# A change to a kernel

A Trainium2 kernel in raw Bass. Each change is traced through the code before it is run; then its result is given, and at the end why.

## The inputs

From the reference program:

~~~python
kernel_name = 'mk_flamingo_gated_d1_seqx_r8_4a3878'
~~~

The reference program's inputs, by name, type and shape:

~~~text
x: float32 [16, 128, 128]
ctx_1024: float32 [16, 128, 128]
g_xattn: float32 [1]
g_ffn: float32 [1]
L0_xattn_Wq: float32 [128, 128]
L0_xattn_bq: float32 [128]
L0_xattn_Wk: float32 [128, 128]
L0_xattn_bk: float32 [128]
L0_xattn_Wv: float32 [128, 128]
L0_xattn_bv: float32 [128]
L0_xattn_Wo: float32 [128, 128]
L0_xattn_bo: float32 [128]
L0_ffn_gate_w: float32 [128, 8]
L0_ffn_gate_b: float32 [8]
L0_ffn_w1: float32 [8, 128, 512]
L0_ffn_b1: float32 [8, 512]
L0_ffn_w2: float32 [8, 512, 128]
L0_ffn_b2: float32 [8, 128]
~~~

## The kernel

This version passes the check below. Parts that the changes do not touch are left out, as marked.

~~~python
import numpy as np
import concourse.bass as bass
from concourse import mybir
from contextlib import ExitStack
SEQS, QLEN, D = 16, 128, 128
HEADS, HD = 16, 8
EXPERTS, HID = 8, 512
TOKENS = SEQS * QLEN
P = 128
CHUNK = 4
CT = CHUNK * QLEN
CHUNKS = SEQS // CHUNK
PAIRS = HEADS // 2
TERMS = 6
STACK = 2 * TERMS * HD
NPART = 3
VW = HD + 1
HC = HID // P
CAP = TOKENS + P
TILES = TOKENS // P + EXPERTS - 1
RW = 2 * D + 1
WROW = HID + HC * D + HC
EPS = 1e-5
Q_TERM = [0, 0, 0, 1, 1, 2]
K_TERM = [0, 1, 2, 0, 1, 0]
def build(nc, io):
    fp32, bf16 = mybir.dt.float32, mybir.dt.bfloat16
    i32, u32 = mybir.dt.int32, mybir.dt.uint32
    ALU, ACT, AX = mybir.AluOpType, mybir.ActivationFunctionType, mybir.AxisListType
    ds = bass.ds
    parts_dram = {n: nc.dram_tensor(f"{n}_parts_dram", [2, NPART, HD * PAIRS, TOKENS], bf16, kind="Internal").ap()
                  for n in "kq"}
    rows_dram = nc.dram_tensor("rows_dram", [EXPERTS * CAP + P, RW], fp32, kind="Internal").ap()
    with ExitStack() as ctx:
        def sb(name, shape, dt=fp32):
            return ctx.enter_context(nc.sbuf_tensor(name, shape, dt))
        def sem(name):
            return ctx.enter_context(nc.semaphore(name))
# ... lines 39 to 43 left out
        gates = sb("gates", [P, 2])
        identb = sb("identb", [P, P], bf16)
        before = sb("before", [P, P], bf16)
        onesb = sb("onesb", [P, P], bf16)
        eights = sb("eights", [P, EXPERTS])
        region = sb("region", [P, EXPERTS])
        upto = sb("upto", [P, EXPERTS, EXPERTS])
        tiles_no = sb("tiles_no", [P, TILES])
        token_no = sb("token_no", [P, SEQS], i32)
        spare = sb("spare", [P, RW])
# ... lines 54 to 60 left out
        eps = sb("eps", [P, 1])
        xn = sb("xn", [P, CHUNK, D])
        xnT = sb("xnT", [P, CT])
        proj = {n: sb(f"{n}_proj", [P, CT]) for n in "kq"}
        rest = sb("rest", [P, CT])
        part = {n: sb(f"{n}_part", [P, NPART, CT], bf16) for n in "kq"}
        qst = sb("qst", [STACK + 2, PAIRS, 2, TOKENS], bf16)
        kst = sb("kst", [STACK + 2, PAIRS, TOKENS], bf16)
        vall = sb("vall", [P, SEQS, HEADS, VW])
        vcur = [sb(f"vcur{u}", [P, HEADS, VW]) for u in range(2)]
        smax = [sb(f"smax{u}", [P, HEADS]) for u in range(2)]
        nmax = [sb(f"nmax{u}", [P, 2, HEADS], bf16) for u in range(2)]
        nmaxT = [sb(f"nmaxT{u}", [2 * HEADS, P], bf16) for u in range(2)]
# ... lines 74 to 92 left out
        ntiles, ends, adjust = (sb(n, [P, EXPERTS]) for n in ("ntiles", "ends", "adjust"))
        tab8 = sb("tab8", [P, EXPERTS, EXPERTS])
        past = sb("past", [P, TILES, EXPERTS])
        past2 = sb("past2", [P, TILES, EXPERTS])
        tile_e, tile_r = sb("tile_e", [P, TILES]), sb("tile_r", [P, TILES])
        tab = sb("tab", [1, 2 * TILES + EXPERTS], i32)
        R = 3
        wexp = [sb(f"wexp{u}", [P, WROW]) for u in range(R)]
        b2x = [sb(f"b2x{u}", [P, D]) for u in range(R)]
        rows = [sb(f"rows{u}", [P, RW]) for u in range(R)]
        rowsT = [sb(f"rowsT{u}", [P, P]) for u in range(R)]
        hidT = [sb(f"hidT{u}", [P, HC, P]) for u in range(R)]
        yb = sb("yb", [P, D])
        result = [x[:, u, :] for u in range(R)]
        bank = [ctx.enter_context(nc.psum_tensor(f"bank{i}", [P, CT], fp32)) for i in range(8)]
        s_w = sem("weights_loaded")
        s_xin = sem("x_loaded")
        s_cin = sem("ctx_loaded")
        s_gates = sem("gates_ready")
        s_zero = sem("stack_zeroed")
# ... lines 113 to 128 left out
        s_s1 = sem("score_quarters_ready")
# ... lines 130 to 134 left out
        s_s2 = sem("shifted_quarters_ready")
# ... lines 136 to 156 left out
        s_rank = sem("ranks_ready")
        s_routed = sem("routed_rows_ready")
        s_scat = sem("routed_rows_scattered")
        s_tab = sem("tile_table_ready")
        s_pad = sem("pads_stored")
        s_tile = [sem(f"tile_loaded_{u}") for u in range(R)]
        s_tt = sem("rows_transposed")
        s_ttc = sem("rowsT_ready")
        s_up = sem("hidden_ready")
        s_ra = sem("relu_by_act")
        s_rv = sem("relu_by_dve")
        s_down = sem("expert_out_ready")
        s_yb = sem("biased_out_ready")
        s_res = sem("result_ready")
        s_out = [sem(f"result_stored_{u}") for u in range(R)]
        class Order:
            def __init__(self, eng):
                self.eng, self.n, self.base = eng, 0, 0
            def after(self, ins):
                self.n += 1
                ins.then_inc(s_chain, 1)
                self.eng.wait_ge(s_chain, self.base + self.n)
            def loop(self, i, length, since):
                self.base, self.n = since + i * length, 0
        def wait(eng, s, value):
            if not (isinstance(value, int) and value <= 0):
                eng.wait_ge(s, value)
        class Item:
            def __init__(self, n, lag, ring, i=None):
                if i is None:
                    self.no = n - lag
                    self.u, self.lap = self.no % ring, self.no // ring
                else:
                    k = n - lag
                    self.no, self.u, self.lap = ring * i + k, k % ring, i + k // ring
        def pipeline(eng, items, first, ring, one_step):
            def straight(n):
                one_step(lambda lag: Item(n, lag, ring) if 0 <= n - lag < items else None)
            for n in range(first):
                straight(n)
            with eng.Fori(0, (items - first) // ring) as i:
                for k in range(ring):
                    one_step(lambda lag: Item(first + k, lag, ring, i))
            for n in range(items, items + first):
                straight(n)
        LAG_MT, LAG_S2, LAG_PV, LAG_OUT = 1, 2, 3, 4
        LAG_UP, LAG_DOWN = 1, 2
        QUARTERS = 4
        def attention(eng, one_step):
            pipeline(eng, SEQS, LAG_OUT, 2, one_step)
        def experts(eng, one_step):
            pipeline(eng, TILES, LAG_DOWN + R, R, one_step)
        def tok(b):
            return ds(b * QLEN, QLEN)
        WEIGHTS = (("wq", wq), ("wk", wk), ("wv", wv), ("wo", wo), ("ident", ident), ("bq", bq), ("bk", bk),
                   ("identb", identb), ("before", before), ("gate_w", gate_w), ("eights", eights),
                   ("region", region), ("tiles_no", tiles_no), ("token_no", token_no), ("spare", spare))
        ROWS = (("bv", bv), ("bo", bo), ("gate_b", gate_b))
        ALL_W = 16 * (len(WEIGHTS) + 1 + len(ROWS) + 2)
        LOADS = 2 * (TERMS + 3)
        block = ctx.enter_context(nc.Block())
        @block.sync
        def _(sp):
            for c in range(CHUNKS):
                wait(sp, s_xin, 16 * c)
                sp.dma_start(x[:, CHUNK * c:CHUNK * (c + 1), :], io["x"][:, CHUNK * c:CHUNK * (c + 1), :]).then_inc(s_xin, 16)
                if c == 0:
                    for name, dst in WEIGHTS[:9]:
                        sp.dma_start(dst[:, :], io[name]).then_inc(s_w, 16)
            for c in range(CHUNKS):
                cols = ds(c * CT, CT)
                for n in "kq":
                    sp.wait_ge(s_part[n], c + 1)
                    for hp in range(2):
                        sp.dma_start(parts_dram[n][hp, :, :, cols].rearrange("s p t -> p s t"),
                                     part[n][64 * hp:64 * (hp + 1), :, :]).then_inc(s_store[n], 16)
                    sp.wait_ge(s_store[n], 32 * (c + 1))
                    if n == "q":
                        sp.wait_ge(s_zero, c + 1)
                    for hp in range(2):
                        src = parts_dram[n][hp].rearrange("s (d g) t -> (s d) g t", g=PAIRS)
                        row = hp * TERMS * HD
                        if n == "k":
                            for s0, parts in ((0, 3), (3, 2), (5, 1)):
                                sp.dma_start(kst[row + s0 * HD:row + (s0 + parts) * HD, :, cols],
                                             src[0:parts * HD, :, cols]).then_inc(s_stack, 16)
                        else:
                            for s, k in enumerate(Q_TERM):
                                sp.dma_start(qst[row + s * HD:row + (s + 1) * HD, :, hp, cols],
                                             src[k * HD:(k + 1) * HD, :, cols]).then_inc(s_stack, 16)
                sp.wait_ge(s_stack, 16 * LOADS * (c + 1))
                sp.sem_inc(s_seq, CHUNK)
            def one_step(item):
                if m := item(LAG_MT):
                    sp.wait_ge(s_mtc, m.no + 1)
                    sp.dma_start(qst[STACK:STACK + 2, :, :, tok(m.no)].rearrange("s g h t -> s (g h) t"),
                                 nmaxT[m.u][:, :]).then_inc(s_mrow[m.u], 16)
            attention(sp, one_step)
            sp.wait_ge(s_tab, 1)
            for e in range(EXPERTS):
                first = sp.value_load(tab[0:1, 2 * TILES + e:2 * TILES + e + 1], min_val=0, max_val=EXPERTS * CAP)
                sp.dma_start(rows_dram[ds(first, P), :], spare[:, :]).then_inc(s_pad, 16)
            sp.wait_ge(s_pad, 16 * EXPERTS)
            sp.wait_ge(s_spare, 16)
            sp.wait_ge(s_scat, 16 * SEQS)
            def load(item):
                if t := item(0):
                    e = sp.value_load(tab[0:1, ds(t.no, 1)], min_val=0, max_val=EXPERTS - 1)
                    first = sp.value_load(tab[0:1, ds(t.no + TILES, 1)], min_val=0, max_val=EXPERTS * CAP)
                    wait(sp, s_out[t.u], 16 * t.lap)
                    sp.dma_start(rows[t.u][:, :], rows_dram[ds(first, P), :]).then_inc(s_tile[t.u], 16)
                    sp.dma_start(wexp[t.u][:, :], io["wexp"][ds(e * P, P), :]).then_inc(s_tile[t.u], 16)
                    sp.dma_start(b2x[t.u][:, :], io["b2"][ds(e, 1), :].to_broadcast([P, D])).then_inc(s_tile[t.u], 16)
            experts(sp, load)
        @block.gpsimd
        def _(pool):
            u32z = qst[0:STACK, :, :, :].bitcast(u32)
            for c in range(CHUNKS):
                nc.gpsimd.memset(u32z[:, :, :, c * CT // 2:(c + 1) * CT // 2], 0).then_inc(s_zero, 1)
            pool.wait_ge(s_w, ALL_W)
            pool.dma_start(rows_dram[EXPERTS * CAP:EXPERTS * CAP + P, :], spare[:, :]).then_inc(s_spare, 16)
            for c in range(CHUNKS):
                pool.wait_ge(s_routed, c + 1)
                for t in range(CHUNK):
                    pool.indirect_dma_start(rows_dram, bass.IndirectOffsetOnAxis(ap=rowpos[:, t:t + 1], axis=0),
                                            routed[:, t, :], None).then_inc(s_scat, 16)
            for t in range(TILES):
                pool.wait_ge(s_res, t + 1)
                pool.indirect_dma_start(io["out"], bass.IndirectOffsetOnAxis(
                    ap=rows[t % R][:, 2 * D:RW].bitcast(u32), axis=0), result[t % R], None,
                    bounds_check=TOKENS - 1, oob_is_err=False).then_inc(s_out[t % R], 16)
            for u in range(R):
                pool.wait_ge(s_out[u], 16 * len(range(u, TILES, R)))
        @block.scalar
        def _(act):
            act.dma_start(ctxT[:, :], io["ctxT"]).then_inc(s_cin, 16)
            for name, dst in WEIGHTS[9:]:
                act.dma_start(dst[:, :], io[name]).then_inc(s_w, 16)
            act.dma_start(upto[:, :, :].rearrange("p a b -> p (a b)"), io["upto"]).then_inc(s_w, 16)
            for name, dst in ROWS:
                act.dma_start(dst[:, :], io[name].to_broadcast([P, dst.shape[1]])).then_inc(s_w, 16)
            for k, name in enumerate(("g_xattn", "g_ffn")):
                act.dma_start(gate_in[:, k:k + 1], io[name].to_broadcast([P, 1])).then_inc(s_w, 16)
            act.wait_ge(s_w, ALL_W)
            nc.scalar.activation(gates[:, :], gate_in[:, :], ACT.Tanh).then_inc(s_gates, 1)
            act.wait_ge(s_ones, 1)
            with act.Fori(0, CHUNKS) as c:
                act.wait_ge(s_var, c + 1)
                nc.scalar.activation(std[:, :], mv[:, :, 1], ACT.Sqrt, bias=eps[:, :]).then_inc(s_std, 1)
                act.wait_ge(s_xt, c + 1)
                act.wait_ge(s_proj["q"], c)
                nc.scalar.activation(xnT[:, :], bank[0][:, :], ACT.Copy).then_inc(s_xtc, 1)
                for n, b_, bias in (("k", 1, bk), ("q", 2, bq)):
                    act.wait_ge(s_proj[n], c + 1)
# ... lines 311 to 314 left out
            def one_step(item):
                if m := item(LAG_MT):
                    act.wait_ge(s_mt, m.no + 1)
                    wait(act, s_mrow[m.u], 16 * m.lap)
                    nc.scalar.activation(nmaxT[m.u][:, :], bank[6][0:2 * HEADS, 0:P // 2].bitcast(bf16), ACT.Copy)\
                      .then_inc(s_mtc, 1)
                for h in range(2):
                    if s := item(LAG_S2):
                        if h == 0:
                            wait(act, s_pv, s.no - 1)
                        for t in (2 * h, 2 * h + 1):
                            act.wait_ge(s_s2, QUARTERS * s.no + t + 1)
                            nc.scalar.activation(probs[s.u][:, 4 * t:4 * t + 4, :].rearrange("p h q -> p (h q)"),
                                                 bank[2 + t % 2][:, :], ACT.Exp, scale=HD ** -0.5).then_inc(s_exp, 1)
                    if h == 0 and (o := item(LAG_OUT)):
                        act.wait_ge(s_ht, o.no + 1)
                        wait(act, s_wo, o.no)
                        nc.scalar.activation(headsT[:, :], bank[6][:, 128:256], ACT.Copy).then_inc(s_htc, 1)
                if v := item(LAG_PV):
                    act.wait_ge(s_pv, v.no + 1)
                    wait(act, s_ott, v.no - 1)
                    nc.scalar.activation(oT[v.u][:, :], bank[4][:, :], ACT.Copy).then_inc(s_ot, 1)
            attention(act, one_step)
            act.wait_ge(s_var2, 1)
            nc.scalar.activation(std2[:, :], mv2[:, :, 1], ACT.Sqrt, bias=eps[:, :]).then_inc(s_std2, 1)
            with act.Fori(0, CHUNKS) as c:
                act.wait_ge(s_rxt, c + 1)
                act.wait_ge(s_gate, c)
                nc.scalar.activation(xnT[:, :], bank[0][:, :], ACT.Copy).then_inc(s_rxtc, 1)
                act.wait_ge(s_shift, c + 1)
                nc.scalar.activation(escore[:, :, :].rearrange("p t e -> p (t e)"),
                                     logit[:, :, :].rearrange("p t e -> p (t e)"), ACT.Exp).then_inc(s_gexp, 1)
            def expert_step(item):
                if t := item(0):
                    act.wait_ge(s_tt, t.no + 1)
                    wait(act, s_up, t.no - R + 1)
                    nc.scalar.activation(rowsT[t.u][:, :], bank[0][:, 0:P], ACT.Copy).then_inc(s_ttc, 1)
                if k := item(LAG_UP):
                    act.wait_ge(s_up, k.no + 1)
                    wait(act, s_down, k.no - R + 1)
                    for c in range(2):
                        bias = wexp[k.u][:, HID + HC * D + c:HID + HC * D + c + 1]
                        ins = nc.scalar.activation(hidT[k.u][:, c, :], bank[1 + k.u][:, c * P:(c + 1) * P], ACT.Relu,
                                                   bias=bias)
                    ins.then_inc(s_ra, 1)
            experts(act, expert_step)
        @block.vector
        def _(dve):
            order = Order(dve)
            V = nc.vector
# ... lines 365 to 372 left out
            L_PREP = 6
            for c in range(CHUNKS):
# ... lines 375 to 389 left out
                for n in "kq":
# ... lines 391 to 396 left out
                    order.after(V.tensor_copy(part[n][:, 1, :], rest[:, :]))
                    V.tensor_tensor(part[n][:, 2, :], rest[:, :], part[n][:, 1, :], ALU.subtract).then_inc(s_part[n], 1)
            assert order.n == L_PREP
            order.base, order.n = L_PREP * CHUNKS, 0
            dve.wait_ge(s_gates, 1)
            for c in range(CHUNKS):
                dve.wait_ge(s_v, c + 1)
                V.tensor_tensor(vall[:, CHUNK * c:CHUNK * (c + 1), :, 0:HD],
                                bank[4 + c][:, :].rearrange("p (b h d) -> p b h d", b=CHUNK, h=HEADS),
                                bv[:, :].rearrange("p (h d) -> p h d", h=HEADS).unsqueeze(1)
                                .to_broadcast([P, CHUNK, HEADS, HD]), ALU.add).then_inc(s_vc, 1)
            order.after(V.tensor_scalar(bo[:, :], bo[:, :], gates[:, 0:1], None, ALU.mult))
            order.after(V.tensor_tensor(x[:, :, :], x[:, :, :], bo[:, :].unsqueeze(1).to_broadcast([P, SEQS, D]), ALU.add))
            dve.wait_ge(s_vc, CHUNKS)
            V.memset(bank[4][:, :], 0.0).then_inc(s_vc, 1)
            def one_step(item):
                if v := item(LAG_PV):
                    wait(dve, s_pv, v.no - 1)
                    V.tensor_copy(vcur[v.u][:, :, :].rearrange("p h w -> p (h w)"),
                                  vall[:, ds(v.no, 1), :, :].rearrange("p b h w -> p (b h w)")).then_inc(s_vcur, 1)
                if o := item(LAG_OUT):
                    dve.wait_ge(s_ott, o.no + 1)
                    wide = bank[5][:, :].rearrange("p (h w) -> p h w", w=32)
                    V.reciprocal(rsum[:, :], wide[:, :, HD]).then_inc(s_rs, 1)
                    dve.wait_ge(s_rs, o.no + 1)
                    wait(dve, s_ht, o.no)
                    V.tensor_tensor(heads_out[:, :, :], wide[:, :, 0:HD],
                                    rsum[:, :].unsqueeze(2).to_broadcast([P, HEADS, HD]), ALU.mult).then_inc(s_norm, 1)
                for h in range(2):
                    if m := item(0):
                        for t in (2 * h, 2 * h + 1):
                            dve.wait_ge(s_s1, QUARTERS * m.no + t + 1)
                            V.reduce_max(smax[m.u][:, 4 * t:4 * t + 4],
                                         bank[t % 2][:, :].rearrange("p (h k) -> p h k", h=4), axis=AX.X).then_inc(s_mx, 1)
                    if h == 0 and o:
                        dve.wait_ge(s_wo, o.no + 1)
                        row = ds(o.no, 1)
                        V.scalar_tensor_tensor(out=x1[:, row, :].rearrange("p a d -> p (a d)"), in0=bank[7][:, 0:D],
                                               scalar=gates[:, 0:1], in1=x[:, row, :].rearrange("p a d -> p (a d)"),
                                               op0=ALU.mult, op1=ALU.add).then_inc(s_x1, 1)
                if m:
                    wait(dve, s_mt, m.no - 1)
                    dve.wait_ge(s_mx, QUARTERS * (m.no + 1))
                    V.tensor_scalar(nmax[m.u][:, 0, :], smax[m.u][:, :], -1.0, None, ALU.mult).then_inc(s_nh, 1)
                    dve.wait_ge(s_nh, m.no + 1)
                    V.scalar_tensor_tensor(out=nmax[m.u][:, 1, :], in0=smax[m.u][:, :], scalar=-1.0,
                                           in1=nmax[m.u][:, 0, :], op0=ALU.mult, op1=ALU.subtract).then_inc(s_nm, 1)
# ... lines 444 to 455 left out
            def wide4(a):
                return a[:, :].unsqueeze(2).to_broadcast(E8)
            def all4(a):
                return a[:, :].unsqueeze(1).to_broadcast(E8)
# ... lines 460 to 520 left out
            ET = [P, TILES, EXPERTS]
            order.after(V.tensor_scalar(adjust[:, :], ntiles[:, :], -float(P), float(CAP), ALU.mult, ALU.add))
            order.after(V.tensor_tensor(past[:, :, :], ends[:, :].unsqueeze(1).to_broadcast(ET),
                                        tiles_no[:, :].unsqueeze(2).to_broadcast(ET), ALU.is_le))
            order.after(V.reduce_sum(tile_e[:, :], past[:, :, :], axis=AX.X))
            order.after(V.tensor_tensor(past2[:, :, :], past[:, :, :], adjust[:, :].unsqueeze(1).to_broadcast(ET), ALU.mult))
            order.after(V.reduce_sum(tile_r[:, :], past2[:, :, :], axis=AX.X))
            order.after(V.scalar_tensor_tensor(out=tile_r[:, :], in0=tiles_no[:, :], scalar=float(P), in1=tile_r[:, :],
                                               op0=ALU.mult, op1=ALU.add))
            V.tensor_scalar(tab[:, 0:TILES], tile_e[0:1, :], float(EXPERTS - 1), None, ALU.min)
            V.tensor_scalar(tab[:, TILES:2 * TILES], tile_r[0:1, :], float(EXPERTS * CAP), None, ALU.min)
            V.tensor_tensor(tab[:, 2 * TILES:], region[0:1, :], count[0:1, :], ALU.add).then_inc(s_tab, 1)
            def expert_step(item):
                if k := item(LAG_UP):
                    dve.wait_ge(s_up, k.no + 1)
                    wait(dve, s_down, k.no - R + 1)
                    for c in range(2, HC):
                        bias = wexp[k.u][:, HID + HC * D + c:HID + HC * D + c + 1]
                        ins = V.tensor_scalar(hidT[k.u][:, c, :], bank[4 + k.u][:, (c - 2) * P:(c - 1) * P], bias, 0.0,
                                              ALU.add, ALU.max)
                    ins.then_inc(s_rv, 1)
                if d := item(LAG_DOWN):
                    dve.wait_ge(s_down, d.no + 1)
                    wait(dve, s_res, d.no)
                    V.tensor_tensor(yb[:, :], bank[7][:, 0:D], b2x[d.u][:, :], ALU.add).then_inc(s_yb, 1)
                    dve.wait_ge(s_yb, d.no + 1)
                    wait(dve, s_out[d.u], 16 * d.lap)
                    V.scalar_tensor_tensor(out=result[d.u], in0=yb[:, :], scalar=gates[:, 1:2],
                                           in1=rows[d.u][:, 0:D], op0=ALU.mult, op1=ALU.add).then_inc(s_res, 1)
            experts(dve, expert_step)
        @block.tensor
        def _(pe):
            M = nc.tensor.matmul
            pe.wait_ge(s_w, ALL_W)
# ... lines 555 to 561 left out
            with pe.Fori(0, CHUNKS) as c:
                pe.wait_ge(s_evac["k"], c)
                M(bank[1][:, :], wk[:, :], ctxT[:, ds(c * CT, CT)], start=True, stop=True).then_inc(s_proj["k"], 1)
                pe.wait_ge(s_xn, c + 1)
                for t in range(CHUNK):
# ... lines 567 to 569 left out
                pe.wait_ge(s_evac["q"], c)
                M(bank[2][:, :], wq[:, :], xnT[:, :], start=True, stop=True).then_inc(s_proj["q"], 1)
            pe.wait_ge(s_evac["q"], CHUNKS)
            pe.wait_ge(s_vc, CHUNKS + 1)
            def one_step(item):
                if m := item(LAG_MT):
                    pe.wait_ge(s_nm, m.no + 1)
                    wait(pe, s_htc, m.no - (LAG_OUT - LAG_MT))
                    wait(pe, s_mtc, m.no)
                    nc.tensor.transpose(bank[6][0:2 * HEADS, 0:P // 2].bitcast(bf16),
                                        nmax[m.u][:, :, :].rearrange("p s h -> p (s h)"), identb[:, :]).then_inc(s_mt, 1)
                s, o, q = item(LAG_S2), item(LAG_OUT), item(0)
                for h in range(2):
                    if s:
                        if h == 0:
                            pe.wait_ge(s_mrow[s.u], 16 * (s.lap + 1))
                        for t in (2 * h, 2 * h + 1):
                            wait(pe, s_exp, QUARTERS * s.no + t - 1)
                            for k in range(2):
                                g = 2 * t + k
                                ins = M(bank[2 + t % 2][:, 256 * k:256 * (k + 1)], kst[:, g, tok(s.no)],
                                        qst[:, g, :, tok(s.no)], start=True, stop=True)
                            ins.then_inc(s_s2, 1)
                    if o and h == 0:
                        pe.wait_ge(s_ot, o.no + 1)
                        wait(pe, s_norm, o.no)
                        for t in range(QUARTERS):
                            ins = nc.tensor.transpose(bank[5][:, t * P:(t + 1) * P], oT[o.u][:, t * P:(t + 1) * P], ident[:, :])
                        ins.then_inc(s_ott, 1)
                    if o and h == 1:
                        pe.wait_ge(s_htc, o.no + 1)
                        wait(pe, s_x1, o.no)
                        M(bank[7][:, 0:D], headsT[:, :], wo[:, :], start=True, stop=True).then_inc(s_wo, 1)
                    if q:
                        for t in (2 * h, 2 * h + 1):
                            if t == 0:
                                pe.wait_ge(s_seq, q.no + 1)
                            wait(pe, s_mx, QUARTERS * q.no + t - 1)
                            for k in range(4):
                                g, hp = 2 * t + k // 2, k % 2
                                ins = M(bank[t % 2][:, k * P:(k + 1) * P], qst[0:STACK, g, hp, tok(q.no)],
                                        kst[0:STACK, g, tok(q.no)], start=True, stop=True)
                            ins.then_inc(s_s1, 1)
                    if o and h == 0:
                        pe.wait_ge(s_norm, o.no + 1)
                        pe.wait_ge(s_mtc, o.no + LAG_OUT if not isinstance(o.no, int) else min(o.no + LAG_OUT, SEQS))
                        nc.tensor.transpose(bank[6][:, 128:256], heads_out[:, :, :].rearrange("p h d -> p (h d)"),
                                            ident[:, :]).then_inc(s_ht, 1)
                if v := item(LAG_PV):
                    pe.wait_ge(s_vcur, v.no + 1)
                    wait(pe, s_ot, v.no)
                    for t in range(QUARTERS):
                        pe.wait_ge(s_exp, QUARTERS * v.no + t + 1)
                        for j in range(4):
                            ins = M(bank[4][32 * j:32 * j + VW, t * P:(t + 1) * P], vcur[v.u][:, 4 * t + j, :],
                                    probs[v.u][:, 4 * t + j, :], start=True, stop=True)
                    ins.then_inc(s_pv, 1)
# ... lines 627 to 642 left out
                M(ranks, before[:, :], chosenb[:, :, :], start=True, stop=False)
                for t in range(CHUNK):
                    n = CHUNK - t
                    ins = M(ranks[:, t + 1:, :], onesb[:, :], chosenb[:, t:t + 1, :].to_broadcast([P, n, EXPERTS]),
                            start=False, stop=t == CHUNK - 1)
                ins.then_inc(s_rank, 1)
            def expert_step(item):
                if t := item(0):
                    pe.wait_ge(s_tile[t.u], 48 * (t.lap + 1))
                    wait(pe, s_ttc, t.no)
                    nc.tensor.transpose(bank[0][:, 0:P], rows[t.u][:, D:2 * D], ident[:, :]).then_inc(s_tt, 1)
                if k := item(LAG_UP):
                    pe.wait_ge(s_ttc, k.no + 1)
                    wait(pe, s_ra, k.no - R + 1)
                    wait(pe, s_rv, k.no - R + 1)
                    for c in range(HC):
                        out = bank[1 + k.u][:, c * P:(c + 1) * P] if c < 2 else bank[4 + k.u][:, (c - 2) * P:(c - 1) * P]
                        ins = M(out, wexp[k.u][:, c * P:(c + 1) * P], rowsT[k.u][:, :], start=True, stop=True)
                    ins.then_inc(s_up, 1)
                if d := item(LAG_DOWN):
                    pe.wait_ge(s_ra, d.no + 1)
                    pe.wait_ge(s_rv, d.no + 1)
                    wait(pe, s_yb, d.no)
                    for c in range(HC):
                        ins = M(bank[7][:, 0:D], hidT[d.u][:, c, :], wexp[d.u][:, HID + c * D:HID + (c + 1) * D],
                                start=c == 0, stop=c == HC - 1)
                    ins.then_inc(s_down, 1)
            experts(pe, expert_step)
def kernel(x, ctx_1024, g_xattn, g_ffn, L0_xattn_Wq, L0_xattn_bq, L0_xattn_Wk, L0_xattn_bk, L0_xattn_Wv, L0_xattn_bv,
           L0_xattn_Wo, L0_xattn_bo, L0_ffn_gate_w, L0_ffn_gate_b, L0_ffn_w1, L0_ffn_b1, L0_ffn_w2, L0_ffn_b2):
    import concourse.bacc as bacc
    from concourse.bass_utils import run_bass_kernel_spmd
    import ml_dtypes
    a = {k: np.asarray(v) for k, v in dict(
        x=x, ctx=ctx_1024, wq=L0_xattn_Wq, bq=L0_xattn_bq, wk=L0_xattn_Wk, bk=L0_xattn_bk, wv=L0_xattn_Wv,
        bv=L0_xattn_bv, wo=L0_xattn_Wo, bo=L0_xattn_bo, gw=L0_ffn_gate_w, gb=L0_ffn_gate_b, w1=L0_ffn_w1,
        b1=L0_ffn_b1, w2=L0_ffn_w2, b2=L0_ffn_b2, gx=g_xattn, gf=g_ffn).items()}
    def by_parity(w):
        return w.reshape(PAIRS, 2, HD, -1).transpose(1, 2, 0, 3).reshape(D, -1)
    f, e = np.float32, np.arange(EXPERTS)
    spare = np.zeros((P, RW), f)
    spare[:, 2 * D] = np.full(P, TOKENS, np.int32).view(f)
    arrays = {
        "x": a["x"].transpose(1, 0, 2), "ctxT": a["ctx"].transpose(2, 0, 1).reshape(D, TOKENS),
        "wq": by_parity(a["wq"]).T, "wk": by_parity(a["wk"]).T, "wv": a["wv"].T, "wo": a["wo"].T,
        "bq": by_parity(a["bq"]), "bk": by_parity(a["bk"]), "bv": a["bv"][None], "bo": a["bo"][None],
        "g_xattn": a["gx"][None], "g_ffn": a["gf"][None], "gate_w": a["gw"], "gate_b": a["gb"][None],
        "wexp": np.concatenate([a["w1"], a["w2"].reshape(EXPERTS, HC, P, D).transpose(0, 2, 1, 3).reshape(EXPERTS, P, HC * D),
                                a["b1"].reshape(EXPERTS, HC, P).transpose(0, 2, 1)], axis=2).reshape(EXPERTS * P, WROW),
        "b2": a["b2"],
        "ident": np.eye(P, dtype=f), "identb": np.eye(P, dtype=ml_dtypes.bfloat16),
        "before": np.triu(np.ones((P, P)), 1).astype(ml_dtypes.bfloat16),
        "eights": np.tile((EXPERTS - e).astype(f), (P, 1)), "region": np.tile((e * CAP).astype(f), (P, 1)),
        "upto": np.tile((e[None, :] <= e[:, None]).astype(f).reshape(1, -1), (P, 1)),
        "tiles_no": np.tile(np.arange(TILES, dtype=f), (P, 1)),
        "token_no": (np.arange(SEQS)[None, :] * P + np.arange(P)[:, None]).astype(np.int32),
        "spare": spare,
    }
    nc = bacc.Bacc("TRN2", target_bir_lowering=False, num_devices=1)
    io, feed = {}, {}
    for name, v in arrays.items():
        v = np.ascontiguousarray(v)
        feed[f"in_{name}"] = v
        io[name] = nc.dram_tensor(f"in_{name}", v.shape, mybir.dt.from_np(v.dtype), kind="ExternalInput").ap()
    io["out"] = nc.dram_tensor("out", [TOKENS, D], mybir.dt.float32, kind="ExternalOutput").ap()
    build(nc, io)
    r = run_bass_kernel_spmd(nc, [feed], core_ids=[0])
    return r.results[0]["out"].reshape(SEQS, QLEN, D)
~~~

## The check

Each version is built for the chip and then run in the instruction-level simulator with its race detector on. The run must end, and the outputs must be finite and agree with the reference within bounds. A version can fail by a data race, a semaphore race, a deadlock, NaN or inf, wrong values, a read of memory that it has not written, or a refusal by the build. The simulator fills memory that was never written with NaN and refuses most reads of bytes that still belong to an earlier tile.

## Change 1, to the kernel above

~~~diff
--- before.py
+++ after.py
@@ -64,7 +64,7 @@
         proj = {n: sb(f"{n}_proj", [P, CT]) for n in "kq"}
         rest = sb("rest", [P, CT])
         part = {n: sb(f"{n}_part", [P, NPART, CT], bf16) for n in "kq"}
-        qst = sb("qst", [STACK + 2, PAIRS, 2, TOKENS], bf16)
+        qst = sb("qst", [P, PAIRS, 2, TOKENS], bf16)
         kst = sb("kst", [STACK + 2, PAIRS, TOKENS], bf16)
         vall = sb("vall", [P, SEQS, HEADS, VW])
         vcur = [sb(f"vcur{u}", [P, HEADS, VW]) for u in range(2)]
@@ -96,14 +96,24 @@
         past2 = sb("past2", [P, TILES, EXPERTS])
         tile_e, tile_r = sb("tile_e", [P, TILES]), sb("tile_r", [P, TILES])
         tab = sb("tab", [1, 2 * TILES + EXPERTS], i32)
-        R = 3
-        wexp = [sb(f"wexp{u}", [P, WROW]) for u in range(R)]
-        b2x = [sb(f"b2x{u}", [P, D]) for u in range(R)]
-        rows = [sb(f"rows{u}", [P, RW]) for u in range(R)]
-        rowsT = [sb(f"rowsT{u}", [P, P]) for u in range(R)]
-        hidT = [sb(f"hidT{u}", [P, HC, P]) for u in range(R)]
-        yb = sb("yb", [P, D])
-        result = [x[:, u, :] for u in range(R)]
+        R = 4
+        space, used = qst[:, :, :, :].rearrange("p g h t -> p (g h t)").bitcast(fp32), [0]
+        def take(n):
+            used[0] += n
+            assert used[0] <= PAIRS * TOKENS
+            return space[:, used[0] - n:used[0]]
+        wexp = take(EXPERTS * WROW).rearrange("p (e w) -> p e w", e=EXPERTS)
+        w1cur = [take(HID + HC) for u in range(R)]
+        rows = [take(RW) for u in range(R)]
+        rowsT = [take(P) for u in range(R)]
+        hidT = [take(HC * P).rearrange("p (c t) -> p c t", c=HC) for u in range(R)]
+        result = [take(D) for u in range(R)]
+        tokens = [sb(f"tokens{u}", [P, 1], i32) for u in range(R)]
+        b2f, b2r = sb("b2f", [P, D]), sb("b2r", [P, D])
+        b2p = sb("b2p", [P, D], bf16)
+        b2m = sb("b2m", [P, D], bf16)
+        my_expert = sb("my_expert", [P, 1])
+        pick = sb("pick", [P, TILES], bf16)
         bank = [ctx.enter_context(nc.psum_tensor(f"bank{i}", [P, CT], fp32)) for i in range(8)]
         s_w = sem("weights_loaded")
         s_xin = sem("x_loaded")
@@ -160,13 +170,15 @@
         s_tab = sem("tile_table_ready")
         s_pad = sem("pads_stored")
         s_tile = [sem(f"tile_loaded_{u}") for u in range(R)]
+        s_wexp = sem("expert_weights_loaded")
+        s_w1 = sem("w1_in_place")
+        s_b2 = sem("b2_split")
         s_tt = sem("rows_transposed")
         s_ttc = sem("rowsT_ready")
         s_up = sem("hidden_ready")
         s_ra = sem("relu_by_act")
         s_rv = sem("relu_by_dve")
         s_down = sem("expert_out_ready")
-        s_yb = sem("biased_out_ready")
         s_res = sem("result_ready")
         s_out = [sem(f"result_stored_{u}") for u in range(R)]
         class Order:
@@ -185,10 +197,10 @@
             def __init__(self, n, lag, ring, i=None):
                 if i is None:
                     self.no = n - lag
-                    self.u, self.lap = self.no % ring, self.no // ring
+                    self.u, self.lap, self.no2 = self.no % ring, self.no // ring, self.no % 2
                 else:
                     k = n - lag
-                    self.no, self.u, self.lap = ring * i + k, k % ring, i + k // ring
+                    self.no, self.u, self.lap, self.no2 = ring * i + k, k % ring, i + k // ring, k % 2
         def pipeline(eng, items, first, ring, one_step):
             def straight(n):
                 one_step(lambda lag: Item(n, lag, ring) if 0 <= n - lag < items else None)
@@ -202,18 +214,24 @@
         LAG_MT, LAG_S2, LAG_PV, LAG_OUT = 1, 2, 3, 4
         LAG_UP, LAG_DOWN = 1, 2
         QUARTERS = 4
+        EXPERTS_FIRST = 7
+        assert (TILES - EXPERTS_FIRST) % R == 0 and EXPERTS_FIRST >= LAG_DOWN + R - 1
         def attention(eng, one_step):
             pipeline(eng, SEQS, LAG_OUT, 2, one_step)
         def experts(eng, one_step):
-            pipeline(eng, TILES, LAG_DOWN + R, R, one_step)
+            pipeline(eng, TILES, EXPERTS_FIRST, R, one_step)
         def tok(b):
             return ds(b * QLEN, QLEN)
         WEIGHTS = (("wq", wq), ("wk", wk), ("wv", wv), ("wo", wo), ("ident", ident), ("bq", bq), ("bk", bk),
                    ("identb", identb), ("before", before), ("gate_w", gate_w), ("eights", eights),
-                   ("region", region), ("tiles_no", tiles_no), ("token_no", token_no), ("spare", spare))
+                   ("region", region), ("b2f", b2f), ("my_expert", my_expert), ("tiles_no", tiles_no), ("token_no", token_no), ("spare", spare))
         ROWS = (("bv", bv), ("bo", bo), ("gate_b", gate_b))
         ALL_W = 16 * (len(WEIGHTS) + 1 + len(ROWS) + 2)
         LOADS = 2 * (TERMS + 3)
+        def pads(eng, parity):
+            for e in range(parity, EXPERTS, 2):
+                first = eng.value_load(tab[0:1, 2 * TILES + e:2 * TILES + e + 1], min_val=0, max_val=EXPERTS * CAP)
+                eng.dma_start(rows_dram[ds(first, P), :], spare[:, :]).then_inc(s_pad, 16)
         block = ctx.enter_context(nc.Block())
         @block.sync
         def _(sp):
@@ -252,21 +270,20 @@
                     sp.dma_start(qst[STACK:STACK + 2, :, :, tok(m.no)].rearrange("s g h t -> s (g h) t"),
                                  nmaxT[m.u][:, :]).then_inc(s_mrow[m.u], 16)
             attention(sp, one_step)
+            sp.wait_ge(s_s1, QUARTERS * SEQS)
+            sp.wait_ge(s_s2, QUARTERS * SEQS)
+            for e in range(EXPERTS):
+                sp.dma_start(wexp[:, e, :], io["wexp"][e * P:(e + 1) * P, :]).then_inc(s_wexp, 16)
             sp.wait_ge(s_tab, 1)
-            for e in range(EXPERTS):
-                first = sp.value_load(tab[0:1, 2 * TILES + e:2 * TILES + e + 1], min_val=0, max_val=EXPERTS * CAP)
-                sp.dma_start(rows_dram[ds(first, P), :], spare[:, :]).then_inc(s_pad, 16)
+            pads(sp, 0)
             sp.wait_ge(s_pad, 16 * EXPERTS)
             sp.wait_ge(s_spare, 16)
             sp.wait_ge(s_scat, 16 * SEQS)
             def load(item):
                 if t := item(0):
-                    e = sp.value_load(tab[0:1, ds(t.no, 1)], min_val=0, max_val=EXPERTS - 1)
                     first = sp.value_load(tab[0:1, ds(t.no + TILES, 1)], min_val=0, max_val=EXPERTS * CAP)
-                    wait(sp, s_out[t.u], 16 * t.lap)
-                    sp.dma_start(rows[t.u][:, :], rows_dram[ds(first, P), :]).then_inc(s_tile[t.u], 16)
-                    sp.dma_start(wexp[t.u][:, :], io["wexp"][ds(e * P, P), :]).then_inc(s_tile[t.u], 16)
-                    sp.dma_start(b2x[t.u][:, :], io["b2"][ds(e, 1), :].to_broadcast([P, D])).then_inc(s_tile[t.u], 16)
+                    wait(sp, s_res, t.no - R + 1)
+                    sp.dma_start(rows[t.u], rows_dram[ds(first, P), :]).then_inc(s_tile[t.u], 16)
             experts(sp, load)
         @block.gpsimd
         def _(pool):
@@ -283,7 +300,7 @@
             for t in range(TILES):
                 pool.wait_ge(s_res, t + 1)
                 pool.indirect_dma_start(io["out"], bass.IndirectOffsetOnAxis(
-                    ap=rows[t % R][:, 2 * D:RW].bitcast(u32), axis=0), result[t % R], None,
+                    ap=tokens[t % R][:, :].bitcast(u32), axis=0), result[t % R], None,
                     bounds_check=TOKENS - 1, oob_is_err=False).then_inc(s_out[t % R], 16)
             for u in range(R):
                 pool.wait_ge(s_out[u], 16 * len(range(u, TILES, R)))
@@ -344,18 +361,19 @@
                 act.wait_ge(s_shift, c + 1)
                 nc.scalar.activation(escore[:, :, :].rearrange("p t e -> p (t e)"),
                                      logit[:, :, :].rearrange("p t e -> p (t e)"), ACT.Exp).then_inc(s_gexp, 1)
+            act.wait_ge(s_tab, 1)
+            pads(act, 1)
             def expert_step(item):
                 if t := item(0):
                     act.wait_ge(s_tt, t.no + 1)
                     wait(act, s_up, t.no - R + 1)
-                    nc.scalar.activation(rowsT[t.u][:, :], bank[0][:, 0:P], ACT.Copy).then_inc(s_ttc, 1)
+                    nc.scalar.activation(rowsT[t.u], bank[0][:, 0:P], ACT.Copy).then_inc(s_ttc, 1)
                 if k := item(LAG_UP):
                     act.wait_ge(s_up, k.no + 1)
                     wait(act, s_down, k.no - R + 1)
                     for c in range(2):
-                        bias = wexp[k.u][:, HID + HC * D + c:HID + HC * D + c + 1]
-                        ins = nc.scalar.activation(hidT[k.u][:, c, :], bank[1 + k.u][:, c * P:(c + 1) * P], ACT.Relu,
-                                                   bias=bias)
+                        ins = nc.scalar.activation(hidT[k.u][:, c, :], bank[1 + k.no2][:, c * P:(c + 1) * P], ACT.Relu,
+                                                   bias=w1cur[k.u][:, HID + c:HID + c + 1])
                     ins.then_inc(s_ra, 1)
             experts(act, expert_step)
         @block.vector
@@ -409,6 +427,12 @@
             order.after(V.tensor_tensor(x[:, :, :], x[:, :, :], bo[:, :].unsqueeze(1).to_broadcast([P, SEQS, D]), ALU.add))
             dve.wait_ge(s_vc, CHUNKS)
             V.memset(bank[4][:, :], 0.0).then_inc(s_vc, 1)
+            parts3 = [slice(32 * k, 32 * k + EXPERTS) for k in range(NPART)]
+            order.after(V.tensor_copy(b2p[:, :], b2f[:, :]))
+            order.after(V.tensor_tensor(b2r[:, :], b2f[:, :], b2p[:, :], ALU.subtract))
+            order.after(V.tensor_copy(b2m[:, :], b2r[:, :]))
+            V.tensor_copy(b2p[parts3[1], :], b2m[parts3[1], :])
+            V.tensor_tensor(b2p[parts3[2], :], b2r[parts3[2], :], b2m[parts3[2], :], ALU.subtract).then_inc(s_b2, 1)
             def one_step(item):
                 if v := item(LAG_PV):
                     wait(dve, s_pv, v.no - 1)
@@ -527,25 +551,31 @@
             order.after(V.reduce_sum(tile_r[:, :], past2[:, :, :], axis=AX.X))
             order.after(V.scalar_tensor_tensor(out=tile_r[:, :], in0=tiles_no[:, :], scalar=float(P), in1=tile_r[:, :],
                                                op0=ALU.mult, op1=ALU.add))
+            order.after(V.tensor_scalar(tile_e[:, :], tile_e[:, :], float(EXPERTS - 1), None, ALU.min))
+            V.tensor_scalar(pick[:, :], tile_e[:, :], my_expert[:, :], None, ALU.is_equal)
             V.tensor_scalar(tab[:, 0:TILES], tile_e[0:1, :], float(EXPERTS - 1), None, ALU.min)
             V.tensor_scalar(tab[:, TILES:2 * TILES], tile_r[0:1, :], float(EXPERTS * CAP), None, ALU.min)
             V.tensor_tensor(tab[:, 2 * TILES:], region[0:1, :], count[0:1, :], ALU.add).then_inc(s_tab, 1)
+            dve.wait_ge(s_wexp, 16 * EXPERTS)
+            dve.wait_ge(s_tab, 1)
             def expert_step(item):
+                if t := item(0):
+                    e = dve.value_load(tab[0:1, ds(t.no, 1)], min_val=0, max_val=EXPERTS - 1)
+                    wait(dve, s_down, t.no - R + 1)
+                    wait(dve, s_rv, t.no - R + 1)
+                    V.tensor_copy(w1cur[t.u], wexp[:, ds(e, 1), HC * D:WROW].rearrange("p a w -> p (a w)")).then_inc(s_w1, 1)
                 if k := item(LAG_UP):
                     dve.wait_ge(s_up, k.no + 1)
-                    wait(dve, s_down, k.no - R + 1)
+                    dve.wait_ge(s_w1, k.no + 1)
                     for c in range(2, HC):
-                        bias = wexp[k.u][:, HID + HC * D + c:HID + HC * D + c + 1]
-                        ins = V.tensor_scalar(hidT[k.u][:, c, :], bank[4 + k.u][:, (c - 2) * P:(c - 1) * P], bias, 0.0,
-                                              ALU.add, ALU.max)
+                        ins = V.tensor_scalar(hidT[k.u][:, c, :], bank[3 + k.no2][:, (c - 2) * P:(c - 1) * P],
+                                              w1cur[k.u][:, HID + c:HID + c + 1], 0.0, ALU.add, ALU.max)
                     ins.then_inc(s_rv, 1)
                 if d := item(LAG_DOWN):
                     dve.wait_ge(s_down, d.no + 1)
-                    wait(dve, s_res, d.no)
-                    V.tensor_tensor(yb[:, :], bank[7][:, 0:D], b2x[d.u][:, :], ALU.add).then_inc(s_yb, 1)
-                    dve.wait_ge(s_yb, d.no + 1)
                     wait(dve, s_out[d.u], 16 * d.lap)
-                    V.scalar_tensor_tensor(out=result[d.u], in0=yb[:, :], scalar=gates[:, 1:2],
+                    V.tensor_copy(tokens[d.u][:, :], rows[d.u][:, 2 * D:RW].bitcast(i32))
+                    V.scalar_tensor_tensor(out=result[d.u], in0=bank[5 + d.no2][:, 0:D], scalar=gates[:, 1:2],
                                            in1=rows[d.u][:, 0:D], op0=ALU.mult, op1=ALU.add).then_inc(s_res, 1)
             experts(dve, expert_step)
         @block.tensor
@@ -588,7 +618,7 @@
                             for k in range(2):
                                 g = 2 * t + k
                                 ins = M(bank[2 + t % 2][:, 256 * k:256 * (k + 1)], kst[:, g, tok(s.no)],
-                                        qst[:, g, :, tok(s.no)], start=True, stop=True)
+                                        qst[0:STACK + 2, g, :, tok(s.no)], start=True, stop=True)
                             ins.then_inc(s_s2, 1)
                     if o and h == 0:
                         pe.wait_ge(s_ot, o.no + 1)
@@ -646,26 +676,33 @@
                     ins = M(ranks[:, t + 1:, :], onesb[:, :], chosenb[:, t:t + 1, :].to_broadcast([P, n, EXPERTS]),
                             start=False, stop=t == CHUNK - 1)
                 ins.then_inc(s_rank, 1)
+            pe.wait_ge(s_tab, 1)
+            pe.wait_ge(s_wexp, 16 * EXPERTS)
+            pe.wait_ge(s_b2, 1)
             def expert_step(item):
                 if t := item(0):
-                    pe.wait_ge(s_tile[t.u], 48 * (t.lap + 1))
+                    pe.wait_ge(s_tile[t.u], 16 * (t.lap + 1))
                     wait(pe, s_ttc, t.no)
                     nc.tensor.transpose(bank[0][:, 0:P], rows[t.u][:, D:2 * D], ident[:, :]).then_inc(s_tt, 1)
                 if k := item(LAG_UP):
                     pe.wait_ge(s_ttc, k.no + 1)
-                    wait(pe, s_ra, k.no - R + 1)
-                    wait(pe, s_rv, k.no - R + 1)
+                    pe.wait_ge(s_w1, k.no + 1)
+                    wait(pe, s_ra, k.no - 1)
+                    wait(pe, s_rv, k.no - 1)
                     for c in range(HC):
-                        out = bank[1 + k.u][:, c * P:(c + 1) * P] if c < 2 else bank[4 + k.u][:, (c - 2) * P:(c - 1) * P]
-                        ins = M(out, wexp[k.u][:, c * P:(c + 1) * P], rowsT[k.u][:, :], start=True, stop=True)
+                        out = bank[(1 if c < 2 else 3) + k.no2][:, c % 2 * P:(c % 2 + 1) * P]
+                        ins = M(out, w1cur[k.u][:, c * P:(c + 1) * P], rowsT[k.u], start=True, stop=True)
                     ins.then_inc(s_up, 1)
                 if d := item(LAG_DOWN):
+                    e = pe.value_load(tab[0:1, ds(d.no, 1)], min_val=0, max_val=EXPERTS - 1)
+                    wait(pe, s_res, d.no - 1)
+                    out = bank[5 + d.no2][:, 0:D]
+                    M(out, pick[:, ds(d.no, 1)].to_broadcast([P, P]), b2p[:, :], start=True, stop=False)
                     pe.wait_ge(s_ra, d.no + 1)
                     pe.wait_ge(s_rv, d.no + 1)
-                    wait(pe, s_yb, d.no)
                     for c in range(HC):
-                        ins = M(bank[7][:, 0:D], hidT[d.u][:, c, :], wexp[d.u][:, HID + c * D:HID + (c + 1) * D],
-                                start=c == 0, stop=c == HC - 1)
+                        ins = M(out, hidT[d.u][:, c, :], wexp[:, ds(e, 1), c * D:(c + 1) * D].rearrange("p a d -> p (a d)"),
+                                start=False, stop=c == HC - 1)
                     ins.then_inc(s_down, 1)
             experts(pe, expert_step)
 def kernel(x, ctx_1024, g_xattn, g_ffn, L0_xattn_Wq, L0_xattn_bq, L0_xattn_Wk, L0_xattn_bk, L0_xattn_Wv, L0_xattn_bv,
@@ -682,14 +719,17 @@
     f, e = np.float32, np.arange(EXPERTS)
     spare = np.zeros((P, RW), f)
     spare[:, 2 * D] = np.full(P, TOKENS, np.int32).view(f)
+    b2f, mine = np.zeros((P, D), f), np.full((P, 1), -1, f)
+    for k in range(NPART):
+        b2f[32 * k:32 * k + EXPERTS], mine[32 * k:32 * k + EXPERTS, 0] = a["b2"], e
     arrays = {
         "x": a["x"].transpose(1, 0, 2), "ctxT": a["ctx"].transpose(2, 0, 1).reshape(D, TOKENS),
         "wq": by_parity(a["wq"]).T, "wk": by_parity(a["wk"]).T, "wv": a["wv"].T, "wo": a["wo"].T,
         "bq": by_parity(a["bq"]), "bk": by_parity(a["bk"]), "bv": a["bv"][None], "bo": a["bo"][None],
         "g_xattn": a["gx"][None], "g_ffn": a["gf"][None], "gate_w": a["gw"], "gate_b": a["gb"][None],
-        "wexp": np.concatenate([a["w1"], a["w2"].reshape(EXPERTS, HC, P, D).transpose(0, 2, 1, 3).reshape(EXPERTS, P, HC * D),
+        "wexp": np.concatenate([a["w2"].reshape(EXPERTS, HC, P, D).transpose(0, 2, 1, 3).reshape(EXPERTS, P, HC * D), a["w1"],
                                 a["b1"].reshape(EXPERTS, HC, P).transpose(0, 2, 1)], axis=2).reshape(EXPERTS * P, WROW),
-        "b2": a["b2"],
+        "b2f": b2f, "my_expert": mine,
         "ident": np.eye(P, dtype=f), "identb": np.eye(P, dtype=ml_dtypes.bfloat16),
         "before": np.triu(np.ones((P, P)), 1).astype(ml_dtypes.bfloat16),
         "eights": np.tile((EXPERTS - e).astype(f), (P, 1)), "region": np.tile((e * CAP).astype(f), (P, 1)),
~~~

### Trace

**Step 1. Hunks in order.**
- `qst` grows from 98 to `P` partitions.
- `R` becomes 4. `wexp`, `w1cur`, `rows`, `rowsT`, `hidT` and `result` become fp32 slices of `qst`. New tensors are `tokens`, `b2f`, `b2r`, `b2p`, `b2m`, `my_expert` and `pick`; `yb` and `b2x` go.
- `s_wexp`, `s_w1` and `s_b2` come; `s_yb` goes.
- `Item` gains `no2`; the experts' prologue is 7 steps; `WEIGHTS` gains two entries; `pads` is split over SP and ACT.
- SP loads all expert weights once, then only `rows` per tile.
- Pool scatters by `tokens`.
- ACT issues odd pads and reads `bank[1 + k.no2]`.
- DVE splits b2, builds `pick`, copies `w1cur`, reads banks 3/4 and 5/6.
- PE slices `qst[0:STACK + 2]`, uses the new banks, and adds b2 by a matmul with `pick`.
- The host reorders `wexp` and builds `b2f` and `mine`.

**Step 2. Do the slices fit?** `qst` has 8*2*2048 bf16 = 65536 bytes per partition, or 16384 fp32, which equals `PAIRS * TOKENS`. WROW = 512+512+4 = 1028. The running total is 8224, +4*516 = 10288, +4*257 = 11316, +512 = 11828, +2048 = 13876, +512 = 14388. The assert holds. Partitions 98 to 127 cost no extra bytes per partition, and the old separate buffers are gone.

**Step 3. Does anything touch `qst` for attention after the overlay begins?** SP waits `s_s1` and `s_s2` at 64, the totals of 4 quarters times 16 sequences, before the first `wexp` DMA. Those matmuls are the printed readers, and they waited for the memset, the stacking DMAs and `s_mrow`. DVE waits `s_wexp` at 128 before its first `w1cur` write, and PE waits it too. `rowsT`, `hidT` and `result` are written after `s_tt`, `s_up` and `s_down`. The `rows` DMAs sit behind the same SP waits. `kst[:, ...]` has 98 partitions and the changed line gives `qst[0:STACK + 2]`, so the contraction sizes agree.

**Step 4. Pipeline indices.** TILES = 23, and (23-7)/4 = 4 trips. At n=7, lag 0 gives u=3, lap=1, no2=1; in the loop `no = 4*i + 7`, `lap = i + 1`. Since 4 is even, `k % 2` is the parity of `no`. The last trip has n = 19..22; the tail n = 23..29 drains lags 1 and 2. Attention's ring is 2, so nothing moves there.

**Step 5. Slot reuse at R=4, taking tile 8 over tile 4.**
- `rows`: SP waits `s_res >= 5`, so tile 4's result is written. The earlier `tokens` copy lies ahead of it in DVE's FIFO, and PE's transpose precedes `s_down`. `s_tile` then needs 16*(lap+1) with one DMA per lap.
- `w1cur`: DVE waits `s_down >= 5` and `s_rv >= 5`. PE's down waits `s_ra`, so ACT's bias reads of tile 4 are over.
- `hidT`: ACT keeps `wait(act, s_down, k.no - R + 1)`. DVE lost that wait, but its `w1cur` copy for the same tile, one step before, already waited `s_down >= 5`.
- `rowsT`: ACT waits `s_up >= 5`.
- `tokens` and `result`: DVE waits `s_out[d.u] >= 16*d.lap` before both writes.

**Step 6. PSUM banks.** Up of tile 8 writes banks 1 and 3 after `s_ra >= 7` and `s_rv >= 7`, so tile 6's readers are finished. ACT reads columns c*128 for c=0,1; DVE reads (c-2)*128; PE writes `c % 2`. Tile 7 lives in banks 2 and 4. Down alternates 5 and 6 after `s_res >= d.no - 1`. The Trainium skill asks for engines to be kept apart by bank and quadrant; these waits do so. `bank[0]` is guarded by `s_ttc`. Routing banks in left-out lines precede `s_tab`, which PE awaits.

**Step 7. Deadlock?** At step n DVE first waits `s_down >= n-3`, given by PE in step n-2. PE's up of n-1 in step n wants `s_w1 >= n`, given in DVE's step n-1. PE's transpose in step n wants the load gated by `s_res >= n-3`, given in DVE's step n-2. PE's down of n-2 wants `s_rv >= n-1` and `s_ra >= n-1`, given in step n-1, and `s_res >= n-3`. DVE then waits `s_up >= n` and `s_down >= n-1`, both in PE's step n. At n=0 to 2 the subtractive waits vanish or are already met. No cycle forms. ACT's `pads` waits `s_tab` after its last `s_gexp`, so DVE is not starved.

**Step 8. Pads.** Four SP and four ACT DMAs add 128 to `s_pad`, and the wait is for 128, the whole. They write distinct expert regions, past each count. SP waits for pads, `s_spare` and `s_scat` before reading rows.

**Step 9. The bias matmul.** `b2f` holds b2 at partitions 0, 32 and 64 and zero elsewhere. `b2p` gets high, middle and low parts there; the three chained operations order their sources. The last two writes are disjoint and start on quadrants, and `s_b2` rides on the later FIFO instruction. `b2f` is loaded before `s_gates` through ACT's `ALL_W` wait. `mine` is -1 elsewhere, so `pick` is one on three rows. The zero-step [P, P] stationary operand yields b2 for every token in fp32. It has `start=True`; the four weight matmuls use `start=False` in the same bank, with no other group there. Clamping `tile_e` to 7 before `pick` matches the clamped table, so unused tiles select an existing expert.

**Step 10. Layout and operands.** The host puts w2 at 0:512, then w1, then b1; DVE copies 512:1028, 516 elements, matching `HID + HC`, and PE reads w2 at `c*D`. The result takes one PSUM input and computes (y + b2)*gate + row. The `tokens` copy is int32, at most 2048, below the exactness limit of 2^24. DVE and PE read `tab` after `s_tab`; so does ACT. In each slot the [P,1] tokens survive until `s_out`.

**Step 11. Can the added `order.after` calls disturb later counts?** Three are added ahead of attention and one near the end. Within the printed code each advances `self.n`. The left-out DVE lines hold the `order.loop` calls and their `since` values, so that part cannot be settled here.

**Step 12. Weighing.** No printed line opens a fault. The riskiest new access is the overlay of `qst`, closed by SP's waits on `s_s1` and `s_s2` and the `s_wexp` waits downstream; next is DVE's `hidT` write, closed by the `w1cur` wait on `s_down`. The remaining doubt is the unseen chain base and register use by `value_load`. The forecast is a pass.

Verdict before the run: it passes the check (chance of passing: 82 in 100).

### Result

The version passed the check.

## Why change 1 passed

A near version read memory that it had not written, or went out of bounds:

~~~text
RuntimeError: Attempt to read data for sbuf tensor tab (id: 89) accessed memory that's uninitialized
~~~

From that version to this one:

~~~diff
--- before.py
+++ after.py
@@ -558,4 +558,5 @@
             V.tensor_tensor(tab[:, 2 * TILES:], region[0:1, :], count[0:1, :], ALU.add).then_inc(s_tab, 1)
             dve.wait_ge(s_wexp, 16 * EXPERTS)
+            dve.wait_ge(s_tab, 1)
             def expert_step(item):
                 if t := item(0):
~~~

The easiest break is on the Vector engine itself. It writes `tab` with three instructions, the last carrying `.then_inc(s_tab, 1)`, and the change then makes it read `tab` through `dve.value_load(tab[0:1, ds(t.no, 1)], ...)`. `dve.wait_ge(s_tab, 1)` stands between them. ACT, PE and SP each have their own wait on `s_tab`, so a reader on the writing engine is the one that looks covered without one.

The near version differs only in lacking that line, and the simulator reported reading `tab` while `uninitialized`. The message names no instruction; the likely reader is the first DVE `value_load`. `dve.wait_ge(s_wexp, 16 * EXPERTS)` orders DMA arrivals and says nothing about `tab`.

The rule comes from the Trainium skill's PSUM page: the sequencer waits only for earlier engine instructions to be dispatched, and an increment attached to the producing instruction fires on its completion. That `value_load` runs on the sequencer is inferred from the message. One wait covers all three writes because VectorE's queue is strict FIFO and the increment sits on the last.

On a chip. No chip run of this version is shown, and a pass in the simulator leaves that open.

The trace in hindsight. The forecast was right. The deciding step is 10, "DVE and PE read `tab` after `s_tab`; so does ACT", which is true but brief: it does not say that DVE is also the writer or why program order is not enough. Step 12 ranks the `qst` overlay first, a sound closure but not the place where the near version broke. The slice total 14388, tail steps 23 to 29 and bank pairs recount correctly. Step 11 rested on left-out lines, as did step 6's remark on routing banks. The pass settles, for the simulator, the chain base and the register use left open in step 12.

To carry over. When a change adds a register load from SBUF on the same engine whose compute instructions wrote those bytes, check for a wait on the last writer's completion semaphore before the load; program order and a wait on unrelated DMAs do not supply it.
